# A change to a kernel

A Trainium2 kernel in raw Bass. Each change is traced through the code before it is run; then its result is given, and at the end why.

## The inputs

From the reference program:

~~~python
kernel_name = 'mk_conv_seq_d2_conv_nchw64_d1e6c0'
~~~

The reference program's inputs, by name, type and shape:

~~~text
x: float32 [16, 64, 128, 128]
L0_conv_lpf: float32 [7]
L1_conv_fg_w1: float32 [16, 64]
L1_conv_fg_w2: float32 [64, 16]
L1_conv_q_w: float32 [64, 64]
L1_conv_q_b: float32 [64]
L1_conv_sr1_w: float32 [64, 64, 8, 8]
L1_conv_sr1_b: float32 [64]
L1_conv_ln1_g: float32 [64]
L1_conv_ln1_b: float32 [64]
L1_conv_kv1_w: float32 [64, 128]
L1_conv_kv1_b: float32 [128]
L1_conv_sr2_w: float32 [64, 64, 16, 16]
L1_conv_sr2_b: float32 [64]
L1_conv_ln2_g: float32 [64]
L1_conv_ln2_b: float32 [64]
L1_conv_kv2_w: float32 [64, 128]
L1_conv_kv2_b: float32 [128]
L1_conv_dw_w: float32 [64, 1, 3, 3]
L1_conv_proj_w: float32 [64, 64]
L1_conv_proj_b: float32 [64]
~~~

## The kernel

This version passes the check below. Parts that the changes do not touch are left out, as marked.

~~~python
from contextlib import ExitStack
import numpy as np
import concourse.bass as bass
from concourse import mybir
F32 = mybir.dt.float32
BF16 = mybir.dt.bfloat16
ALU = mybir.AluOpType
ACT = mybir.ActivationFunctionType
AX = mybir.AxisListType
B, C, S = 16, 64, 128
NPIX = S * S
HALF = NPIX // 2
RANK = NPIX // 2
KH = 65
STEPS = 26
WAITS = 4
AHEAD = 2
WEIGHS = (2, 4, 7)
STAGES = {(0, 2): (1, 0, 6), (0, 6): (1, 1, 6), (1, 4): (1, 2, 6), (1, 9): (1, 3, 7),
          **{(8 * g - 12 + j, 9): (g, j, 7) for g in (2, 3) for j in range(4)}}
LOADS = {u: 2 if u == 2 else 4 * u - 8 for u in range(2, 8)}
NP = 3
CUTS = [HALF * i // NP for i in range(NP + 1)]
MIDS = [a + int(0.46 * (b - a)) for a, b in zip(CUTS, CUTS[1:])]
SIGNED = sum(b - m for m, b in zip(MIDS, CUTS[1:]))
FEWER = 2.0 * (RANK - SIGNED)
P = C // 2
MID = 5
BIG = 2.0 ** 100
SMALL = {}
# ... lines 31 to 39 left out
NSMALL = _off
SIGNALS = (
    "up_ps t1 tm yw_ps yr dn_ps vt tr_ps vv vr z_ps zz xr ru_ps rt rw_ps ry rd_ps rb mw_ps my mb mv_ps mq mz_ps mzz zcl zst0 zst1 zst2 zst3 zad "
    "md_v md_p md_cv md_ca md_r md_fs md_g md_lift md_raise md_ta md_tb md_got md_mm md_row md_end "
    "f_ps s1 re_ps im_ps sq im sqi mag sqt mz mt_ps mgt h_ps gelu g_ps sig "
    "av inv_ps rr xi_ps xf xt_ps xfd xfa "
# ... lines 46 to 50 left out
def program(nc, xa, xb, lev, msel, xh, small, sr1w, sr2w, out, nb=B):
    ctx = ExitStack()
    with ctx:
        def sb(name, shape, dt=F32):
            return ctx.enter_context(nc.sbuf_tensor(name, shape, dt))
        cst = sb("cst", [128, NSMALL])
        R5 = sb("R5", [128, 2048])
        R6 = sb("R6", [128, 8192])
        R1 = sb("R1", [128, 10240])
        R2 = sb("R2", [128, 8448])
        Z = sb("Z", [128, C, S])
        R4 = sb("R4", [128, 8448])
        W = sb("Wk", [128, 3072])
# ... lines 64 to 68 left out
        KST = sb("KST", [104, 4, 320], BF16)
        identb = sb("identb", [128, 128], BF16)
        pairb = sb("pairb", [128, 64], BF16)
        ps = ctx.enter_context(nc.psum_tensor("ps", [128, 8, 512], F32))
        def c(name, rows=128):
            o, w = SMALL[name]
            return cst[0:rows, o:o + w]
        xc = R6[:, :]
        junk = R5[:, 0:1024].bitcast(BF16)
        junka = R5[:, 1024:2048].bitcast(BF16)
        MF = [R5[:, 256 * i:256 * i + 256].bitcast(BF16) for i in range(2)]
        TF = [R5[:, 512 + 512 * i:1024 + 512 * i] for i in range(2)]
        dg = W[0:64, 2560:2624]
        XH = [(R4, R2)[k // 4][:, o:o + 1024].rearrange("p (c w) -> p c w", c=8)
              for k, o in enumerate([0, 1024, 2048, 3072, 4352, 5376, 6400, 7424])]
        SP = R1[:, 0:2 * C * KH].rearrange("p (c s k) -> p c s k", c=C, s=2)
        MAG = R4[:, 0:66 * C].rearrange("p (k c) -> p k c", c=C)
        GATE = R4[:, 66 * C:132 * C].rearrange("p (c k) -> p c k", c=C)
        MAGT = R2[:, 0:33 * 128]
        HID = R2[:, 33 * 128:33 * 128 + 1152]
        XF = R2[:, 0:S * C].rearrange("p (w c) -> p w c", c=C)
        XFT = R4[:, 0:64 * S].rearrange("p (v h) -> p v h", h=S)
        PB = R1[:, :].rearrange("p (b k n) -> p b k n", b=2, k=10)
        T1 = [R1[:, 532 * i:532 * i + 532].rearrange("p (h c n) -> p h c n", h=2, c=2) for i in range(2)]
        Y = [R1[:, 1064 + 1024 * i:2088 + 1024 * i].rearrange("p (j n) -> p j n", j=2) for i in range(2)]
        VT = [R1[:, 3112 + 512 * i:3624 + 512 * i] for i in range(2)]
        V = [R1[:, 4136 + 1024 * i:5160 + 1024 * i].rearrange("p (h g n) -> p h g n", h=2, g=4) for i in range(2)]
        XR = R4[:, 4224:4320].rearrange("p (g w) -> p g w", w=6)
        T1R = R4[0:96, 4320:4581]
        YR = R4[0:80, 4581:4842]
        RB = [R4[:, 4842 + 192 * i:5034 + 192 * i].rearrange("p (h g w) -> p h g w", h=2, w=6) for i in range(2)]
        T1M = [R4[:, 5226 + 80 * i:5306 + 80 * i].rearrange("p (g y) -> p g y", y=MID) for i in range(2)]
        YM = R4[:, 5386:5546].rearrange("p (j n) -> p j n", j=2)
        BD = R4[0:80, 5546:5626].rearrange("p (g y) -> p g y", y=MID)
        VM = R4[0:80, 5626:5754]
        ZM = [R4[0:96, 5754 + 128 * i:5882 + 128 * i] for i in range(2)]
        ZS = R1[:, 6184:8232].rearrange("p (g w) -> p g w", g=16)
        SQR = [W[:, 260 * i:260 * i + 260].rearrange("p (g k) -> p g k", g=4) for i in range(2)]
        SQI = [W[:, 520 + 260 * i:780 + 260 * i].rearrange("p (g k) -> p g k", g=4) for i in range(2)]
        S1 = [W[:, 1040 + 520 * i:1560 + 520 * i].rearrange("p (g h k) -> p g h k", g=4, h=2) for i in range(2)]
        GG = [W[:, 520 * i:520 * i + 520].rearrange("p (g s k) -> p g s k", g=4, s=2) for i in range(2)]
        RR = [W[:, 1040 + 512 * i:1552 + 512 * i] for i in range(2)]
        XS, XQ, XN, KK = (R2[0:64, 320 * i:320 * i + 320] for i in range(4))
        VS = R2[0:64, 1280:1664]
        KS = R2[0:64, 1664:2144].bitcast(BF16).rearrange("p (l k) -> p l k", l=3)
        VX = R2[:, 2944:3328].rearrange("p (b k) -> p b k", b=12)
        XP = R2[:, 2944:3264]
        VP1 = R2[0:64, 2144:2468].rearrange("p (a b) -> p a b", a=18)
        VP2 = R2[0:64, 2468:2568].rearrange("p (a b) -> p a b", a=10)
        QL = [R2[:, 3328:4352].bitcast(BF16), R2[:, 0:1024].bitcast(BF16)]
        TAP1 = R1[:, 0:2048].rearrange("p (t o) -> p t o", o=64)
        TAP2 = R1[:, 2048:10240].rearrange("p (t o) -> p t o", o=64)
        QH = [R5[:, 0:1024].bitcast(BF16), R4[:, 0:1024].bitcast(BF16)]
        QM = [R5[:, 1024:2048].bitcast(BF16), R4[:, 1024:2048].bitcast(BF16)]
        QS = [R6[0:104, 4096 * i:4096 * i + 4096].bitcast(BF16)
              .rearrange("p (h n) -> p h n", h=4) for i in range(2)]
        QS.append(R2[0:104, 4352:8448].bitcast(BF16).rearrange("p (h n) -> p h n", h=4))
        MX = [R2[:, 2576 + 16 * i:2592 + 16 * i].rearrange("p (a b) -> p a b", a=4) for i in range(2)]
        M8 = [R2[:, 2608 + 16 * i:2624 + 16 * i].bitcast(BF16).rearrange("p (a b c) -> p a b c", a=4, c=2)
              for i in range(2)]
        RD = [R2[:, 2640 + 16 * i:2656 + 16 * i] for i in range(2)]
        MR = [W[0:8, 2560 + 256 * i:2816 + 256 * i].bitcast(BF16) for i in range(2)]
        OR = [W[:, 512 * i:512 * i + 512] for i in range(2)]
        ON = W[:, 1024:1280]
        OX = W[:, 1280:1536]
        RS = [W[:, 1536 + 512 * i:2048 + 512 * i] for i in range(2)]
        (up_ps, t1, tm, yw_ps, yr, dn_ps, vt, tr_ps, vv, vr, z_ps, zz, xr, ru_ps, rt, rw_ps, ry, rd_ps, rb,
# ... lines 136 to 142 left out
         *in_xh, in_c, stored) = signals = [ctx.enter_context(nc.semaphore(n)) for n in SIGNALS]
# ... lines 144 to 146 left out
        NU = 8
        NT = 4 * NU
        o9, _ = SMALL["dw"]
        segs = ((0, 256, "1", VP1, 16), (256, 320, "2", VP2, 8))
        lo, cnt, gg, hi = st[:, 0:1], st[:, 80:88], st[:, 9:10], st[:, 11:12]
        pm, other, hs = st[:, 12:14], st[:, 14:16], st[:, 16:16 + STEPS + 1]
        mm, mids, lift, uu = st[:, 64:80], st[:, 46:48], st[:, 48:49], st[:, 10:11]
        m1 = st[:, 50:54]
        def P0(n, rows=128):
            return ps[0:rows, 7, 496:496 + n]
        class Bank7:
            def __init__(self):
                self.reader, self.asked = None, 0
            def free(self, e):
                if self.reader:
                    e.wait_ge(*self.reader)
            def ask(self):
                self.asked += 1
                self.reader = (md_g, self.asked)
        def pe_median(e, b7):
            for _ in range(4):
                yield
            e.wait_ge(md_v, 1)
            b7.free(e)
            e.matmul(P0(1), lhsT=c("swap"), rhs=pm[:, 0:1], start=True, stop=True).then_inc(md_p, 1)
            b7.ask()
            for k in range(STEPS):
                for _ in range(NP):
                    yield
                e.wait_ge(md_cv, NP * (k + 1))
                e.wait_ge(md_ca, NP * (k + 1))
                b7.free(e)
                e.matmul(P0(2 * NP), lhsT=c("pair"), rhs=cnt[:, 0:2 * NP], start=True, stop=False)
                e.matmul(P0(NP), lhsT=c("pair"), rhs=cnt[:, 0:NP], start=False, stop=True).then_inc(md_p, 1)
                b7.ask()
            for i in range(17):
                if i < 16:
                    e.wait_ge(md_ta, i + 1)
                    b7.free(e)
                    for q in range(4):
                        j = q % 2
                        op = e.matmul(ps[64 * j:64 * j + 64, 7, 336:464], lhsT=pairb[:, :], rhs=MF[i % 2][:, 128 * q:128 * q + 128],
                                      start=i == 0 and q < 2, stop=i == 15 and q > 1)
                    op.then_inc(md_fs, 1)
                yield
                if i > 0:
                    yield
            b7.reader = (md_r, 1)
            b7.free(e)
            e.matmul(P0(1), lhsT=c("pair"), rhs=cnt[:, 0:1], start=True, stop=True).then_inc(md_p, 1)
            b7.ask()
# ... lines 198 to 200 left out
            b7.ask()
            yield
            e.wait_ge(md_row, 2)
            b7.free(e)
            e.matmul(P0(1, 64), lhsT=row[0:1, 0:64], rhs=ones[0:1, 0:1], start=True, stop=True).then_inc(md_p, 1)
            b7.ask()
            yield
            e.wait_ge(md_row, 3)
            b7.free(e)
            e.matmul(ps[:, 7, 448:512], lhsT=ones[:, :], rhs=dg, start=True, stop=True).then_inc(md_p, 1)
        def act_median(e):
            for _ in range(4):
                yield
            for k in range(STEPS):
                mid = mids[:, k % 2:k % 2 + 1]
                e.wait_ge(md_v, 2 + k)
                for i in range(NP):
                    o1, o2 = MIDS[i], CUTS[i + 1]
                    if k or i:
                        e.wait_ge(md_ca, NP * k + i)
                    e.activation(junka[:, 0:o2 - o1], xc[:, o1:o2], ACT.Sign, bias=mid, scale=-1.0,
                                 accum_out=cnt[:, NP + i:NP + i + 1]).then_inc(md_ca, 1)
                    yield
            for _ in range(33 + 2):
                yield
        def pool_median(e):
            for _ in range(4):
                yield
            for k in range(STEPS):
                mid = mids[:, k % 2:k % 2 + 1]
                for _ in range(NP):
                    yield
                e.wait_ge(md_g, 2 + k)
                if k:
                    e.wait_ge(md_raise, k)
                e.tensor_scalar(lift, gg, FEWER, BIG, ALU.is_lt, ALU.mult).then_inc(md_lift, 1)
                e.wait_ge(md_lift, 2 * k + 1)
                e.tensor_tensor(lift, lift, mid, ALU.add).then_inc(md_lift, 1)
            for i in range(17):
                if i < 16:
                    e.wait_ge(md_ta, i + 1)
                    if i > 1:
                        e.wait_ge(md_mm, i - 1)
                    e.tensor_tensor(TF[i % 2], MF[i % 2], xc[:, 512 * i:512 * i + 512], ALU.add).then_inc(md_tb, 1)
                yield
                if i > 0:
                    yield
            yield
            yield
        def dve_median(e, halves):
            for k in range(4):
                if halves[k // 2] is not None and k % 2 == 0:
                    e.wait_ge(halves[k // 2], 32)
                e.tensor_reduce(m1[:, k:k + 1], xc[:, 2048 * k:2048 * k + 2048], axis=AX.X, op=ALU.max,
                                apply_absolute_value=True).then_inc(md_got, 1)
                yield
            e.wait_ge(md_got, 4)
            e.tensor_reduce(pm[:, 0:1], m1, axis=AX.X, op=ALU.max).then_inc(md_v, 1)
# ... lines 259 to 261 left out
            e.wait_ge(md_g, 1)
            e.tensor_tensor(hi, other[:, 0:1], pm[:, 0:1], ALU.max).then_inc(md_got, 1)
            e.wait_ge(md_got, 5)
            e.tensor_scalar(hs, c("halves"), hi, None, ALU.mult).then_inc(md_v, 1)
            for k in range(STEPS):
                mid, then = mids[:, k % 2:k % 2 + 1], mids[:, (k + 1) % 2:(k + 1) % 2 + 1]
                e.wait_ge(md_v, 2 + k)
                for i in range(NP):
                    o0, o1 = CUTS[i], MIDS[i]
                    if k or i:
                        e.wait_ge(md_cv, NP * k + i)
                    e.tensor_scalar(junk[:, 0:o1 - o0], xc[:, o0:o1], mid, None, ALU.is_le, ALU.add,
                                    accum_out=cnt[:, i:i + 1]).then_inc(md_cv, 1)
                    if i == 1 and k:
                        e.wait_ge(md_lift, 2 * k)
                        e.tensor_tensor(hi, hi, lift, ALU.min).then_inc(md_raise, 1)
                    yield
                e.wait_ge(md_p, 2 + k)
                e.tensor_reduce(gg, P0(2 * NP), axis=AX.X, op=ALU.add).then_inc(md_g, 1)
                if k < STEPS - 1:
                    e.wait_ge(md_g, 2 + k)
                    e.tensor_scalar(uu, gg, FEWER, hs[:, k + 1:k + 2], ALU.is_lt, ALU.mult).then_inc(md_got, 1)
                    e.wait_ge(md_got, 6 + k)
                    e.scalar_tensor_tensor(then, uu, hs[:, k + 2:k + 3], mid, ALU.subtract, ALU.add).then_inc(md_v, 1)
            e.wait_ge(md_lift, 2 * STEPS)
            e.tensor_tensor(hi, hi, lift, ALU.min).then_inc(md_v, 1)
            e.wait_ge(md_v, STEPS + 2)
            for i in range(17):
                if i < 16:
                    if i > 1:
                        e.wait_ge(md_tb, i - 1)
                        e.wait_ge(md_fs, i - 1)
                    e.tensor_scalar(MF[i % 2], xc[:, 512 * i:512 * i + 512], hi, BIG, ALU.is_le, ALU.mult).then_inc(md_ta, 1)
                yield
                if i > 0:
                    e.wait_ge(md_tb, i)
                    e.tensor_reduce(mm[:, i - 1:i], TF[(i - 1) % 2], axis=AX.X, op=ALU.min).then_inc(md_mm, 1)
                    yield
            e.wait_ge(md_fs, 16)
            e.tensor_reduce(cnt[:, 0:1], ps[:, 7, 336:464], axis=AX.X, op=ALU.add).then_inc(md_r, 1)
            e.wait_ge(md_mm, 16)
            e.tensor_reduce(pm[:, 0:1], mm, axis=AX.X, op=ALU.min).then_inc(md_row, 1)
            e.wait_ge(md_p, STEPS + 2)
            e.tensor_scalar(gg, P0(1), (RANK + 0.5) * BIG, None, ALU.is_ge).then_inc(md_g, 1)
            e.wait_ge(md_p, STEPS + 3)
            e.tensor_copy(row[:, :], ps[0:1, 7, 384:512]).then_inc(md_g, 1)
            e.wait_ge(md_g, STEPS + 3)
            e.tensor_tensor(row[:, 0:64], row[:, 0:64], row[:, 64:128], ALU.min).then_inc(md_row, 1)
            yield
            v2, q = st[0:64, 44:45], st[0:64, 45:46]
            e.wait_ge(md_p, STEPS + 4)
            e.tensor_tensor(v2, P0(1, 64), hi[0:64], ALU.subtract).then_inc(md_g, 1)
            e.tensor_scalar(gg[0:64], gg[0:64], -0.5, 0.5, ALU.mult, ALU.add).then_inc(md_got, 1)
            e.wait_ge(md_got, STEPS + 5)
            e.tensor_tensor(v2, v2, gg[0:64], ALU.mult).then_inc(md_got, 1)
            e.wait_ge(md_got, STEPS + 6)
            e.tensor_tensor(q, v2, hi[0:64], ALU.add).then_inc(md_got, 1)
            e.wait_ge(md_got, STEPS + 7)
            e.tensor_scalar(q, q, -1.0, 0.0, ALU.mult, ALU.max).then_inc(md_got, 1)
            e.wait_ge(md_got, STEPS + 8)
            e.tensor_scalar(dg, c("ident", 64)[:, 0:64], q, None, ALU.mult).then_inc(md_row, 1)
            yield
            e.wait_ge(md_p, STEPS + 5)
            e.tensor_copy(sB[:, :], ps[:, 7, 448:512]).then_inc(md_end, 1)
        def load_next(e, it, half):
            src = (xa, xb)[half][bass.ds(it, 1), :, :, :].rearrange("a c t n -> (a t) c n")
            for t in range(2):
                e.dma_start(xc[64 * t:64 * t + 64, 4096 * half:4096 * half + 4096], src[t, :, :]).then_inc(in_xc[half], 16)
        def load_image(e, it, k):
            xr_ = xh[bass.ds(it, 1), :, :].rearrange("a h n -> (a h) n")
            e.dma_start(XH[k].rearrange("p c w -> p (c w)"), xr_[:, 1024 * k:1024 * k + 1024]).then_inc(in_xh[k], 16)
        def add_median(e, k):
            e.tensor_tensor(XH[k], XH[k], sB[:, 8 * k:8 * k + 8].unsqueeze(2).to_broadcast([128, 8, 128]), ALU.add)
        def load_unit(e, u, a=0, b=24):
            g, par, k = u // 2, u % 2, u % 3
            e.wait_ge(ql, 4 * g + 4)
            if u >= 3:
                e.wait_ge(sc_ps, 40 * (u - 2))
            for n in range(a, b):
                r, h = n // 4, n % 4
                r0 = 64 * par + 16 * h
                e.dma_start(QS[k][16 * r:16 * r + 16, h, :],
                            (QH, QH, QH, QM, QM, QL)[r][g == 2][r0:r0 + 16, :]).then_inc(in_qs[k], 16)
        def loaded(u):
            return 16 * 24 * (u // 3 + 1)
        def free_levels(e, g):
            for u in {1: (0, 1), 3: (2, 3)}.get(g, ()):
                e.wait_ge(in_qs[u % 3], loaded(u))
        def tensor(e):
            b7 = Bank7()
            med = pe_median(e, b7)
            def slot(n):
                for _ in range(n):
                    next(med, None)
            def rest_up(b):
                e.wait_ge(xr, b + 1)
                b7.free(e)
                e.matmul(ps[0:96, 7, 0:261], lhsT=XR.rearrange("p g w -> p (g w)"), rhs=ut[:, 0:261],
                         start=True, stop=True).then_inc(ru_ps, 1)
                b7.reader = (rt, b + 1)
            def rest_across(b):
                b7.free(e)
                e.wait_ge(rt, b + 1)
                e.matmul(ps[0:80, 7, 0:261], lhsT=c("ur", 96), rhs=T1R, start=True, stop=True).then_inc(rw_ps, 1)
                b7.reader = (ry, b + 1)
            def rest_down(b):
                b7.free(e)
                e.wait_ge(ry, b + 1)
                for h in range(2):
                    op = e.matmul(ps[:, 7, 96 * h:96 * h + 96], lhsT=YR[:, 133 * h:133 * h + 128], rhs=c("dbd", 80),
                                  start=True, stop=True)
                op.then_inc(rd_ps, 1)
                b7.reader = (rb, b + 1)
            def mid_up(b):
                b7.free(e)
                e.wait_ge(tm, 8 * b + 8)
                for j in range(2):
                    op = e.matmul(ps[:, 7, 80 * j:80 * j + 80], lhsT=ut[:, 133 * j:133 * j + 128],
                                  rhs=T1M[b % 2].rearrange("p g y -> p (g y)"), start=True, stop=True)
                op.then_inc(mw_ps, 1)
                b7.reader = (my, b + 1)
            def mid_across(b):
                b7.free(e)
                e.wait_ge(my, b + 1)
                e.wait_ge(mb, b + 1)
                e.matmul(ps[0:80, 7, 0:128], lhsT=BD.rearrange("p g y -> p (g y)"), rhs=c("dxr", 80), start=True, stop=False)
                for j in range(2):
                    op = e.matmul(ps[0:80, 7, 64 * j:64 * j + 64], lhsT=YM[:, j, :], rhs=c(f"d{j}"), start=False, stop=j == 1)
                op.then_inc(mv_ps, 1)
                b7.reader = (mq, b + 1)
            def mid_down(b):
                b7.free(e)
                e.wait_ge(mq, b + 1)
                e.matmul(ps[0:96, 7, 0:128], lhsT=c("dbz", 80), rhs=VM, start=True, stop=True).then_inc(mz_ps, 1)
                b7.reader = (mzz, b + 1)
# ... lines 397 to 507 left out
            for grp in range(9):
# ... lines 509 to 519 left out
                op.then_inc(g_ps, 1)
                slot(1 if grp % 3 else 0)
            for n in range(18):
                m = n - 1
# ... lines 524 to 537 left out
                m = n - 2
                if 0 <= m:
                    k = m % 2
                    e.wait_ge(rr, m + 1)
                    if m > 1:
                        e.wait_ge(xf, m - 1)
                    else:
                        e.wait_ge(sig, 9)
                    e.matmul(ps[:, 2 + k, :], lhsT=c("edft"), rhs=RR[k], start=True, stop=True).then_inc(xi_ps, 1)
                slot(2)
            e.wait_ge(xf, 16)
            for grp in range(16):
                k = grp % 4
                if grp > 3:
                    if k % 2:
                        e.wait_ge(xfa, grp // 4 * 2 - 1 + k // 2)
                    else:
                        e.wait_ge(xfd, grp // 4 * 2 - 1 + k // 2)
                for i in range(4):
                    v = 4 * grp + i
                    op = e.transpose(ps[:, k, 128 * i:128 * i + 128], XF[:, 2 * v:2 * v + 2, :].rearrange("p w c -> p (w c)"),
                                     c("ident"))
                op.then_inc(xt_ps, 1)
                slot(1 if grp % 4 == 3 else 0)
            b6, b7 = [(xfd, 8)], [(md_end, 1)]
            def stage(g, j, bk):
                v0 = 16 * g + 4 * j
                bank = b7 if bk == 7 else b6
                e.wait_ge(*bank[0])
                if g == 0:
                    e.wait_ge(xfa, 8)
                e.matmul(ps[:, bk, :], lhsT=c("qw"), rhs=XFT[:, v0:v0 + 4, :], start=True, stop=True).then_inc(q_ps, 1)
                bank[0] = (qr, 4 * g + j + 1)
            def conv2(part):
                for x in range(32 * part, 32 * part + 32):
                    i, j, r = x // 8, x % 8, 64 * (x % 2)
                    if x in (0, 33, 65):
                        e.wait_ge(in_w2[x // 32], 16)
                    op = e.matmul(ps[r:r + 64, 1, 0:64].rearrange("p (a b) -> p a b", a=8), lhsT=TAP2[:, x, :],
                                  rhs=XFT[:, j::8, i::16], start=x < 2, stop=x >= 126)
                    if x == 127:
                        op.then_inc(c2_ps, 1)
            stage(0, 0, 6)
            e.wait_ge(in_w1, 16)
            e.wait_ge(xfd, 8)
            e.wait_ge(xfa, 8)
            for n in range(32):
                i, j, r = n // 4, n % 4, 64 * (n % 2)
                op = e.matmul(ps[r:r + 64, 0, 0:256].rearrange("p (a b) -> p a b", a=16), lhsT=TAP1[:, n, :],
                              rhs=XFT[:, j::4, i::8], start=n < 2, stop=n >= 30)
            op.then_inc(c1_ps, 1)
            for j in range(1, 4):
                stage(0, j, 6)
                conv2(j - 1)
            conv2(3)
            e.wait_ge(kd, 2)
            e.wait_ge(ka, 1)
            e.matmul(ps[0:64, 2, 0:320], lhsT=c("pair")[:, 0:64], rhs=XP, start=True, stop=True).then_inc(kp, 1)
            e.wait_ge(kd, 3)
            e.matmul(ps[0:64, 0, 0:320], lhsT=c("ones64", 64), rhs=XS[:, :], start=True, stop=True).then_inc(kp, 1)
            e.wait_ge(kd, 5)
# ... lines 599 to 614 left out
            def maxima(u, s4, i):
                g, h0, blk_, bq = 32 * u + 8 * s4 + i, 2 * (i % 2), i // 2, i % 2
                if i == 0 and s4 == 0:
                    e.wait_ge(in_qs[u % 3], loaded(u))
                if g > 1:
                    e.wait_ge(mx, g - 1)
                for r in range(2):
                    q = QS[u % 3][0:96, h0 + r, 512 * s4 + 128 * blk_:512 * s4 + 128 * blk_ + 128]
                    op = e.matmul(ps[:, 2 + 2 * bq + r, 0:320], lhsT=q, rhs=KST[0:96, h0 + r, :], start=True, stop=True)
                op.then_inc(mx_ps, 1)
            def lay_max(t):
                pb = ps[:, 6, 0:256].bitcast(BF16)
                e.wait_ge(m8, 2 * t + 2)
                e.wait_ge(*b6[0])
                for i in range(4):
                    op = e.transpose(pb[0:8, 128 * i:128 * i + 128], M8[t % 2][:, i, :, :].rearrange("p a b -> p (a b)"),
                                     identb[:, :])
                op.then_inc(lay_ps, 1)
                b6[0] = (mr, t + 1)
# ... lines 634 to 649 left out
            def values():
                e.wait_ge(kg, 35)
                for i in range(3):
                    op = e.transpose(ps[:, 7, 64 * i:64 * i + 64], VS[:, 128 * i:128 * i + 128], c("ident", 64)[:, 0:64])
                op.then_inc(va_ps, 1)
                b7[0] = (vx, 1)
# ... lines 656 to 669 left out
            def denominators(t):
                e.wait_ge(ou, t + 1)
                e.wait_ge(*b6[0])
                for i in range(4):
                    op = e.transpose(ps[:, 6, 128 * i:128 * i + 128], OR[t % 2][:, 128 * i:128 * i + 128], c("ident"))
                op.then_inc(den_ps, 1)
                b6[0] = (on, t + 1)
            def turn_back(t):
                e.wait_ge(on, t + 1)
                e.wait_ge(*b6[0])
                for i in range(2):
                    op = e.transpose(ps[:, 6, 128 * i:128 * i + 128], ON[:, 128 * i:128 * i + 128], c("ident"))
                op.then_inc(ot_ps, 1)
                b6[0] = (ox, t + 1)
            def project_out(t):
                e.wait_ge(ox, t + 1)
                for i in range(2):
                    op = e.matmul(ps[:, 6, 128 * i:128 * i + 128], lhsT=OX[:, 128 * i:128 * i + 128], rhs=c("pw"),
                                  start=True, stop=True)
                op.then_inc(po_ps, 1)
                b6[0] = (zo, t + 1)
# ... lines 691 to 716 left out
        def vector(e):
            med = dve_median(e, [None, in_xc[1]])
            def slot(n):
                for _ in range(n):
                    next(med, None)
# ... lines 722 to 765 left out
            for n in range(17):
                slot(1)
                if n < 16:
                    k = n % 2
# ... lines 770 to 781 left out
            for grp in range(9):
# ... lines 783 to 786 left out
                e.tensor_copy(MAGT[:, 512 * grp:512 * grp + 128 * np_], ps[:, 5 + grp % 2, 0:128 * np_]).then_inc(mgt, 1)
                slot(1 if grp % 3 else 0)
            for grp in range(12):
                slot(1)
            for n in range(18):
                if n < 16:
                    k, s4 = n % 2, slice(4 * n, 4 * n + 4)
                    if n == 0:
                        e.wait_ge(sig, 9)
                        e.wait_ge(mag, 16)
                        e.wait_ge(im, 16)
                    if n > 1:
                        e.wait_ge(inv_ps, n - 1)
                    e.tensor_tensor(GG[k], SP[:, s4, :, :], GATE[:, s4, 0:65].unsqueeze(2).to_broadcast([128, 4, 2, 65]),
                                    ALU.mult).then_inc(av, 1)
                slot(1)
                m = n - 2
                if 0 <= m:
                    e.wait_ge(xi_ps, m + 1)
                    e.tensor_tensor(XF[:, :, 4 * m:4 * m + 4].rearrange("p w g -> p g w"),
                                    ps[:, 2 + m % 2, :].rearrange("p (g w) -> p g w", g=4), Z[:, 4 * m:4 * m + 4, :],
                                    ALU.add).then_inc(xf, 1)
                slot(1)
            for grp in range(0, 16, 2):
                e.wait_ge(xt_ps, grp + 1)
                if grp == 0:
                    e.wait_ge(av, 16)
                e.tensor_copy(XFT[:, 4 * grp:4 * grp + 4, :],
                              ps[:, grp % 4, :].rearrange("p (v h) -> p v h", h=S)).then_inc(xfd, 1)
                slot(1 if grp % 4 == 2 else 0)
            def stage(g, j, bk):
                o = 512 * j
                e.wait_ge(qh, 4 * g + j + 1)
                if 4 * g + j > 1:
                    e.wait_ge(ql, 4 * g + j - 1)
                e.scalar_tensor_tensor(RS[j % 2], ps[:, bk, :], c("qb"), QH[g == 2][:, o:o + 512],
                                       ALU.add, ALU.subtract).then_inc(qr, 1)
            for j in range(4):
                stage(0, j, 6)
                zj = Z[:, :, 32 * j:32 * j + 32]
                if j == 0:
                    e.wait_ge(xf, 16)
                e.tensor_tensor(zj, zj, c("pb").unsqueeze(2).to_broadcast([128, C, 32]), ALU.add).then_inc(zb, 1)
            e.wait_ge(xt_ps, 16)
            e.memset(R2[0:64, 2144:2568], 0.0).then_inc(kd, 1)
            e.wait_ge(c2_ps, 1)
            e.tensor_copy(XP[:, 256:320], ps[:, 1, 0:64]).then_inc(kd, 1)
            e.wait_ge(kp, 1)
            e.tensor_scalar(XS[:, 0:256], ps[0:64, 2, 0:256], c("sr1b", 64), None, ALU.add)
            e.tensor_scalar(XS[:, 256:320], ps[0:64, 2, 256:320], c("sr2b", 64), None, ALU.add).then_inc(kd, 1)
            e.wait_ge(kp, 2)
            e.tensor_tensor(XS[:, :], XS[:, :], ps[0:64, 0, 0:320], ALU.subtract).then_inc(kd, 1)
            e.wait_ge(kd, 4)
            e.tensor_tensor(XQ[:, :], XS[:, :], XS[:, :], ALU.mult).then_inc(kd, 1)
            e.wait_ge(kp, 3)
            e.tensor_scalar(XQ[:, :], ps[0:64, 1, 0:320], 1e-5, None, ALU.add).then_inc(kd, 1)
            e.wait_ge(ka, 2)
            e.reciprocal(XQ[:, :], XQ[:, :]).then_inc(kd, 1)
            e.wait_ge(kd, 7)
            e.tensor_tensor(XN[:, :], XS[:, :], XQ[:, :], ALU.mult).then_inc(kd, 1)
            e.wait_ge(kd, 8)
            for s0, s1_, n, vp, w in segs:
                op = e.tensor_scalar(XN[:, s0:s1_], XN[:, s0:s1_], c(f"ln{n}g", 64), c(f"ln{n}b", 64), ALU.mult, ALU.add)
            op.then_inc(kd, 1)
            for i, (s0, s1_, n, vp, w) in enumerate(segs):
# ... lines 852 to 862 left out
            def maxima(u, s4, i):
                g, h0, blk_, bq = 32 * u + 8 * s4 + i, 2 * (i % 2), i // 2, i % 2
                e.wait_ge(mx_ps, g + 1)
                e.tensor_reduce(MX[(4 * u + s4) % 2][:, blk_, h0:h0 + 2], ps[:, 2 + 2 * bq:4 + 2 * bq, 0:320],
                                axis=AX.X, op=ALU.max).then_inc(mx, 1)
            def split_max(t):
                k = t % 2
                e.wait_ge(mx, 8 * t + 8)
                if t > 1:
                    e.wait_ge(lay_ps, t - 1)
                e.tensor_copy(M8[k][:, :, :, 0], MX[k]).then_inc(m8, 1)
                e.wait_ge(m8, 2 * t + 1)
                e.tensor_tensor(M8[k][:, :, :, 1], MX[k], M8[k][:, :, :, 0], ALU.subtract).then_inc(m8, 1)
# ... lines 876 to 891 left out
            def denominators(t):
                heads = ps[:, 6, :].rearrange("p (a d) -> p a d", a=16)
                e.wait_ge(den_ps, t + 1)
                e.reciprocal(RD[t % 2], heads[:, :, 16]).then_inc(rc, 1)
                if t:
                    e.wait_ge(ot_ps, t)
                e.wait_ge(rc, t + 1)
                e.tensor_tensor(ON.rearrange("p (a d) -> p a d", a=16), heads[:, :, 0:16],
                                RD[t % 2].unsqueeze(2).to_broadcast([128, 16, 16]), ALU.mult).then_inc(on, 1)
            def project_out(t):
                u, s4 = t // 4, t % 4
                w0 = 2 * (16 * (u // 2) + 4 * s4) + u % 2
                zo_ = Z[:, :, w0:w0 + 7:2]
                e.wait_ge(po_ps, t + 1)
                if t == 0:
                    e.wait_ge(zb, 4)
                e.tensor_tensor(zo_, ps[:, 6, 0:256].rearrange("p (w c) -> p c w", w=4), zo_, ALU.add).then_inc(zo, 1)
            for t in range(AHEAD):
                for i in range(8):
# ... lines 911 to 928 left out
        def scalar(e):
            med = act_median(e)
            def slot(n):
                for _ in range(n):
                    next(med, None)
# ... lines 934 to 1011 left out
            def stage(g, j, bk):
                o = 512 * j
                e.wait_ge(q_ps, 4 * g + j + 1)
                if j == 0:
                    free_levels(e, g)
                e.activation(QH[g == 2][:, o:o + 512], ps[:, bk, :], ACT.Identity, bias=c("qb")).then_inc(qh, 1)
# ... lines 1018 to 1032 left out
            def lay_max(t):
                pb = ps[:, 6, 0:256].bitcast(BF16)
                e.wait_ge(lay_ps, t + 1)
                if t > 1:
                    e.wait_ge(in_m[t % 2], 16 * (t // 2))
                e.activation(MR[t % 2], pb[0:8, :], ACT.Copy).then_inc(mr, 1)
# ... lines 1039 to 1063 left out
        def gpsimd(e):
            med = pool_median(e)
            def slot(n):
                for _ in range(n):
                    next(med, None)
            def gather(b):
                if b:
                    e.wait_ge(ru_ps, b)
                for i in range(2):
                    op = e.tensor_copy(XR[:, 8 * i:8 * i + 8, :], XH[2 * b + i][:, :, 61:67])
                op.then_inc(xr, 1)
            e.memset(ZS, 0.0).then_inc(zcl, 1)
            gather(0)
            for n in range(P + 5):
                if n < P:
                    b, o = n // 8, 2 * (n % 8)
                    e.wait_ge(t1, n + 1)
                    if b > 1 and o == 0:
                        e.wait_ge(mw_ps, b - 1)
                    e.tensor_tensor(T1M[b % 2][:, o:o + 2, :], T1[n % 2][:, 0, :, 128:133], T1[n % 2][:, 1, :, 128:133],
                                    ALU.add).then_inc(tm, 1)
                    if o == 14 and b < 3:
                        gather(b + 1)
                slot(1 if n > 1 else 0)
                if n < P and n % 8 == 2:
                    b = n // 8
# ... lines 1090 to 1092 left out
                    e.tensor_tensor(BD, c("bdm", 80).rearrange("p (g y) -> p g y", y=MID),
                                    YR[:, 128:133].unsqueeze(1).to_broadcast([80, 16, MID]), ALU.mult).then_inc(mb, 1)
                m = n - 3
                if 0 <= m < P:
# ... lines 1097 to 1099 left out
                    part = V[gq % 2][:, :, o:o + 2, 61:67]
                    e.tensor_tensor(part, part, RB[b % 2][:, :, 2 * (m % 8):2 * (m % 8) + 2, :], ALU.add).then_inc(vr, 1)
                if n >= 12 and n % 8 > 3:
                    b, i = n // 8 - 1, n % 8 - 4
                    e.wait_ge(zst[b], 96)
                    e.wait_ge(zz, 4 * b + 4)
                    for q in range(i, i + 1 if b < 3 else 4):
                        rows = Z[:, 16 * b + 4 * q:16 * b + 4 * q + 4, :]
                        e.tensor_tensor(rows, rows, ZS[:, 4 * q:4 * q + 4, :], ALU.add).then_inc(zad, 1)
                slot(1 if n >= P or n % 4 == 0 < n else 0)
            for n in range(17):
                slot(1)
                m = n - 1
                if m >= 0:
                    k = m % 2
                    e.wait_ge(im, m + 1)
                    e.tensor_tensor(SQI[k], SP[:, 4 * m:4 * m + 4, 1, :], SP[:, 4 * m:4 * m + 4, 1, :], ALU.mult).then_inc(sqi, 1)
                    e.wait_ge(sqi, m + 1)
                    e.wait_ge(sq, m + 1)
                    e.tensor_tensor(MAG[:, 0:65, 4 * m:4 * m + 4].rearrange("p k g -> p g k"), SQR[k], SQI[k],
                                    ALU.add).then_inc(mag, 1)
            slot(18)
            for _ in med:
                pass
            def stage(g, j, bk):
                o = 512 * j
                mid, low = QM[g == 2][:, o:o + 512], QL[g == 2][:, o:o + 512]
                e.wait_ge(qr, 4 * g + j + 1)
                if j == 0:
                    free_levels(e, g)
                e.tensor_copy(mid, RS[j % 2]).then_inc(qm, 1)
                e.wait_ge(qm, 4 * g + j + 1)
                e.tensor_tensor(low, RS[j % 2], mid, ALU.subtract).then_inc(ql, 1)
# ... lines 1133 to 1136 left out
            for i, (s0, s1_, n, vp, w) in enumerate(segs):
                dst = (VS[:, 0:256] if n == "1" else VS[:, 256:320]).rearrange("p (a b) -> p a b", a=w)
                for t9 in range(9):
                    dx, dy = t9 // 3, t9 % 3
                    sc = cst[0:64, o9 + 3 * dy + dx:o9 + 3 * dy + dx + 1]
                    part = (XS, XN)[t9 % 2][:, 0:w * w].rearrange("p (a b) -> p a b", a=w) if t9 else dst
                    e.tensor_scalar(part, vp[:, dx:dx + w, dy:dy + w], sc, None, ALU.mult).then_inc(kg, 1)
                    steps += 1
                    if t9:
                        e.wait_ge(kg, steps)
                        e.tensor_tensor(dst, dst, part, ALU.add).then_inc(kg, 1)
                        steps += 1
                        if t9 < 8:
# ... lines 1150 to 1152 left out
            for t in range(NT + 2):
                u, s4 = t // 4, t % 4
                live, prev = t < NT, 0 <= t - 1 < NT
                for w in range(10):
                    if (t, w) in STAGES:
                        stage(*STAGES[t, w])
                    if w == 9 and live and u == 7:
                        for k in (2 * s4, 2 * s4 + 1):
                            e.wait_ge(in_xh[k], 16)
                            add_median(e, k)
        def sync(e, it):
            load_next(e, it, 1)
            for b in range(4):
                e.wait_ge(zad, 4 * b) if b else e.wait_ge(zcl, 1)
                e.wait_ge(mzz, b + 1)
                for z in range(6):
                    e.dma_start(ZS[61 + z:62 + z, :, :], ZM[b % 2][16 * z:16 * z + 16, :]).then_inc(zst[b], 16)
            e.wait_ge(av, 8)
            e.dma_start(TAP1[:, :, :], sr1w).then_inc(in_w1, 16)
            e.dma_start(TAP2[:, 0:33, :], sr2w[:, 0:33, :]).then_inc(in_w2[0], 16)
            e.wait_ge(av, 16)
            e.dma_start(TAP2[:, 33:65, :], sr2w[:, 33:65, :]).then_inc(in_w2[1], 16)
            e.dma_start(TAP2[:, 65:128, :], sr2w[:, 65:128, :]).then_inc(in_w2[2], 16)
            e.wait_ge(md_end, 1)
            load_unit(e, 0)
            load_unit(e, 1)
            def lay_max(t):
                u, s4 = t // 4, t % 4
                e.wait_ge(mr, t + 1)
                if u >= 3:
                    e.wait_ge(sc_ps, 40 * (u - 2))
                e.dma_start(QS[u % 3][96:104, :, 512 * s4:512 * s4 + 512],
                            MR[t % 2].unsqueeze(1).to_broadcast([8, 4, 512])).then_inc(in_m[t % 2], 16)
            for t in range(AHEAD):
                lay_max(t)
            for t in range(NT):
                u, s4 = t // 4, t % 4
                if t and t + AHEAD - 1 < NT:
                    lay_max(t + AHEAD - 1)
                if u == 6:
                    if s4 == 0:
                        e.wait_ge(q_ps, 16)
                        e.wait_ge(ql, 16)
                        e.wait_ge(sc_ps, 240)
                    for k in (2 * s4, 2 * s4 + 1):
                        load_image(e, it, k)
                if u == 7 and s4 == 0:
                    e.wait_ge(sc_ps, 280)
                    load_next(e, it, 0)
                for v, t0 in LOADS.items():
                    if t0 <= t < t0 + 4:
                        load_unit(e, v, 6 * (t - t0), 6 * (t - t0) + 6)
            e.wait_ge(in_xc[0], 32)
            e.wait_ge(zo, NT)
            e.sem_clear(stored)
            e.dma_start(out[bass.ds(it, 1), :, :].rearrange("a h n -> (a h) n"),
                        Z[:, :, :].rearrange("p c w -> p (c w)")).then_inc(stored, 16)
        def first_tensor(e):
            e.wait_ge(in_c, 16)
            e.wait_ge(vm, 1)
            for _ in pe_median(e, Bank7()):
                pass
        def first_vector(e):
            e.wait_ge(in_w1, 16)
            e.tensor_copy(selk[:, :, :, :].rearrange("p a b c -> p (a b c)"), R2[0:64, 0:1152])
            e.wait_ge(in_w2[0], 16)
            e.tensor_copy(KST[96:104, :, :].rearrange("p a b -> p (a b)"), R2[96:104, 2000:3280])
            e.wait_ge(in_c, 16)
            e.tensor_copy(identb[:, :], c("ident"))
            e.tensor_copy(pairb[:, :], c("pair")[:, 0:64])
            e.memset(ones[:, :], 1.0).then_inc(vm, 1)
            e.memset(st[:, 60:61], 0.0).then_inc(stored, 16)
            for _ in dve_median(e, in_xc):
                pass
        def first_scalar(e):
            e.wait_ge(in_xc[0], 32)
            e.wait_ge(in_xc[1], 32)
            for _ in act_median(e):
                pass
        def first_gpsimd(e):
            e.wait_ge(in_xc[0], 32)
            e.wait_ge(in_xc[1], 32)
            for _ in pool_median(e):
                pass
            e.wait_ge(md_end, 1)
            for k in range(8):
                e.wait_ge(in_xh[k], 16)
                add_median(e, k)
        def first_sync(e):
            e.dma_start(cst[:, :], small).then_inc(in_c, 16)
            e.dma_start(R2[0:64, 0:1152], lev).then_inc(in_w1, 16)
            e.dma_start(R2[96:104, 2000:3280], msel).then_inc(in_w2[0], 16)
            load_next(e, B - 2, 0)
            load_next(e, B - 1, 1)
            for k in range(8):
                load_image(e, B - 1, k)
            e.wait_ge(md_end, 1)
            e.sem_clear(in_xc[0])
            load_next(e, B - 1, 0)
            e.wait_ge(in_xc[0], 32)
        cleared = range(signals[0].num, stored.num)
        with nc.Block() as blk:
            blk.sync(first_sync)
            blk.gpsimd(first_gpsimd)
            blk.scalar(first_scalar)
            blk.vector(first_vector)
            blk.tensor(first_tensor)
        nc.sync.sem_clear(cleared)
        nc.all_engine_barrier()
        with nc.Fori(0, nb) as it:
            with nc.Block() as blk:
                blk.sync(lambda e: sync(e, it))
                blk.gpsimd(gpsimd)
                blk.scalar(scalar)
                blk.vector(vector)
                blk.tensor(tensor)
            nc.sync.sem_clear(cleared)
            nc.all_engine_barrier()
        nc.sync.wait_ge(stored, 16)
def host_layout(inp):
    g = {k[8:] if k.startswith("L") else k: np.asarray(v) for k, v in inp.items()}
    sm = np.zeros((128, NSMALL), np.float32)
    def put(name, a, r0=0):
        o, w = SMALL[name]
        sm[r0:r0 + a.shape[0], o:o + a.shape[1]] = a
# ... lines 1278 to 1290 left out
    put("halves", np.tile(2.0 ** (1 - np.arange(STEPS + 1)), (128, 1)))
# ... lines 1292 to 1328 left out
    put("qb", np.tile(g["q_b"], 2).reshape(128, 1))
# ... lines 1330 to 1336 left out
    put("pb", np.tile(g["proj_b"], (128, 1)))
    def taps(w, k):
        return np.ascontiguousarray(w.reshape(64, 64, k, k // 2, 2).transpose(4, 1, 2, 3, 0).reshape(128, k * k // 2, 64))
# ... lines 1340 to 1351 left out
def kernel(**inputs):
    import concourse.bacc as _bacc
    from concourse.bass_utils import run_bass_kernel_spmd as _run
    nc = _bacc.Bacc("TRN2", target_bir_lowering=False, num_devices=1)
    arrays = host_layout(inputs)
    args = [nc.dram_tensor(k, a.shape, F32, kind="ExternalInput").ap() for k, a in arrays.items()]
    args.append(nc.dram_tensor("out_dram", (B, S, C * S), F32, kind="ExternalOutput").ap())
    program(nc, *args)
    r = _run(nc, [arrays], core_ids=[0])
    return np.ascontiguousarray(r.results[0]["out_dram"].reshape(B, S, C, S).transpose(0, 2, 1, 3))
~~~

## The check

Each version is built for the chip and then run in the instruction-level simulator with its race detector on. The run must end, and the outputs must be finite and agree with the reference within bounds. A version can fail by a data race, a semaphore race, a deadlock, NaN or inf, wrong values, a read of memory that it has not written, or a refusal by the build. The simulator fills memory that was never written with NaN and refuses most reads of bytes that still belong to an earlier tile. The race detector takes semaphore waits and drains, with what follows from them, as order. Queue order serves between TensorE's matmuls and transposes, except in the row-tile case below; on another engine it does not order a compute instruction's write after an earlier compute instruction's read, whatever the distance. It also counts as data races, when nothing orders them, two engines on one PSUM bank and 32-partition quadrant, reads included; two matmuls from different row tiles of one tiling mode into one bank and quadrant; and two Pool instructions in which different Q7 cores both read or both write the same 16 partitions, the cores being counted from each operand's start partition. A wait on an engine's compute instruction covers its earlier compute instructions. Most reads of SBUF or PSUM bytes last written under another tensor's name are refused, padding included.

## Change 1, to the kernel above

~~~diff
--- before.py
+++ after.py
@@ -76,8 +76,8 @@
         xc = R6[:, :]
         junk = R5[:, 0:1024].bitcast(BF16)
         junka = R5[:, 1024:2048].bitcast(BF16)
-        MF = [R5[:, 256 * i:256 * i + 256].bitcast(BF16) for i in range(2)]
-        TF = [R5[:, 512 + 512 * i:1024 + 512 * i] for i in range(2)]
+        MF = [R5[:, 256 * i:256 * i + 256].bitcast(BF16) for i in range(3)]
+        TF = [R5[:, 768 + 512 * i:1280 + 512 * i] for i in range(2)]
         dg = W[0:64, 2560:2624]
         XH = [(R4, R2)[k // 4][:, o:o + 1024].rearrange("p (c w) -> p c w", c=8)
               for k, o in enumerate([0, 1024, 2048, 3072, 4352, 5376, 6400, 7424])]
@@ -179,13 +179,15 @@
                 e.matmul(P0(2 * NP), lhsT=c("pair"), rhs=cnt[:, 0:2 * NP], start=True, stop=False)
                 e.matmul(P0(NP), lhsT=c("pair"), rhs=cnt[:, 0:NP], start=False, stop=True).then_inc(md_p, 1)
                 b7.ask()
+            for _ in range(2):
+                yield
             for i in range(17):
                 if i < 16:
                     e.wait_ge(md_ta, i + 1)
                     b7.free(e)
                     for q in range(4):
                         j = q % 2
-                        op = e.matmul(ps[64 * j:64 * j + 64, 7, 336:464], lhsT=pairb[:, :], rhs=MF[i % 2][:, 128 * q:128 * q + 128],
+                        op = e.matmul(ps[64 * j:64 * j + 64, 7, 336:464], lhsT=pairb[:, :], rhs=MF[i % 3][:, 128 * q:128 * q + 128],
                                       start=i == 0 and q < 2, stop=i == 15 and q > 1)
                     op.then_inc(md_fs, 1)
                 yield
@@ -241,7 +243,7 @@
                     e.wait_ge(md_ta, i + 1)
                     if i > 1:
                         e.wait_ge(md_mm, i - 1)
-                    e.tensor_tensor(TF[i % 2], MF[i % 2], xc[:, 512 * i:512 * i + 512], ALU.add).then_inc(md_tb, 1)
+                    e.tensor_tensor(TF[i % 2], MF[i % 3], xc[:, 512 * i:512 * i + 512], ALU.add).then_inc(md_tb, 1)
                 yield
                 if i > 0:
                     yield
@@ -288,10 +290,10 @@
             e.wait_ge(md_v, STEPS + 2)
             for i in range(17):
                 if i < 16:
-                    if i > 1:
-                        e.wait_ge(md_tb, i - 1)
-                        e.wait_ge(md_fs, i - 1)
-                    e.tensor_scalar(MF[i % 2], xc[:, 512 * i:512 * i + 512], hi, BIG, ALU.is_le, ALU.mult).then_inc(md_ta, 1)
+                    if i > 2:
+                        e.wait_ge(md_tb, i - 2)
+                        e.wait_ge(md_fs, i - 2)
+                    e.tensor_scalar(MF[i % 3], xc[:, 512 * i:512 * i + 512], hi, BIG, ALU.is_le, ALU.mult).then_inc(md_ta, 1)
                 yield
                 if i > 0:
                     e.wait_ge(md_tb, i)
@@ -1072,8 +1074,8 @@
                 for i in range(2):
                     op = e.tensor_copy(XR[:, 8 * i:8 * i + 8, :], XH[2 * b + i][:, :, 61:67])
                 op.then_inc(xr, 1)
+            gather(0)
             e.memset(ZS, 0.0).then_inc(zcl, 1)
-            gather(0)
             for n in range(P + 5):
                 if n < P:
                     b, o = n // 8, 2 * (n % 8)
@@ -1259,7 +1261,7 @@
             blk.tensor(first_tensor)
         nc.sync.sem_clear(cleared)
         nc.all_engine_barrier()
-        with nc.Fori(0, nb) as it:
+        with nc.Fori(0, nb, hint_back_edge=True) as it:
             with nc.Block() as blk:
                 blk.sync(lambda e: sync(e, it))
                 blk.gpsimd(gpsimd)
~~~

### Trace

1. The diff, hunk by hunk.
 - Views: `MF` grows to three views at R5 columns 0-255, 256-511 and 512-767. `TF` moves to 768-1279 and 1280-1791.
 - `pe_median`: two bare `yield`s are added between the STEPS loop and the 17-trip tail. The matmul reads `MF[i % 3]` into PSUM bank 7, columns 336-463.
 - `pool_median`: it reads `MF[i % 3]` and writes `TF[i % 2]`.
 - `dve_median`: the waits become `md_tb, i - 2` and `md_fs, i - 2` for i > 2. The write goes to `MF[i % 3]`.
 - `gpsimd`: `gather(0)` now precedes `e.memset(ZS, 0.0)`; the semaphores are xr and zcl.
 - `Fori` gets `hint_back_edge=True`.

2. Space and overlap in R5. The end at 1792 is below 2048. `CUTS` is 0, 1365, 2730, 4096 if HALF were 8192/2, but HALF = 128*128/2 = 8192, so CUTS = 0, 2730, 5461, 8192. MIDS - CUTS is about 1255 or 1256, so junk covers about 628 fp32 columns. junka has about 1476 bf16, which is columns 1024-1761. Is Pool's TF[0] write at 1024-1279 ordered after ACT's junka write? Pool waits `md_ta`. DVE issues that after `md_v, STEPS + 2`, itself behind `md_p`, which PE issued after `e.wait_ge(md_ca, NP * (k + 1))`. The order holds. MF[2] overlaps DVE's own junk, and it is ordered by md_cv through md_p.

3. Reuse of MF over three slots. At i = 3 DVE rewrites MF[0] after md_tb >= 1 and md_fs >= 1, which are the reads of i = 0. At i = 8 it rewrites MF[2] after counts of 6, the reads of i = 5. At i = 15 it waits for 13, the reads of i = 12. Each count names the former occupant exactly. TF[i % 2] keeps `md_mm, i - 1`, and its only reader is the DVE reduce of i-2. PE waits `md_ta, i + 1` before it reads. This closes.

4. The generators are advanced by slots, so two additional yields move PE relative to the others. Yields before the tail are 4 + 26*3 = 82. The gpsimd slots are all printed. The first loop has 37 trips: `slot(1 if n > 1 else 0)` gives 35, and `n >= P or n % 4 == 0 < n` gives 5 + 7 = 12, in all 47. Then come 17, then `slot(18)`, total 82. The printed DVE parts match that last 18: the 9-group loop gives 6 and the 12-group loop gives 12. Most of the earlier slots of DVE and tensor are left out. The Pool count fixes the intended alignment, which puts the tail at advance 83, the first of the 18-trip inverse loop.

5. DVE tail by advance number. i = 0 ends at yield 83, and i takes 2i+82 and 2i+83 for i >= 1. i = 16 takes 114 and 115. Advance 116 runs `wait_ge(md_fs, 16)`, the reduces, and the waits for md_p STEPS+2 and STEPS+3, then yields. Advance 117 starts with `e.wait_ge(md_p, STEPS + 4)`. In the 18-trip loop trip n has advance 83+2n, then the XF add for m = n-2, then advance 84+2n. Advance 117 is therefore the first slot of n = 17, ahead of the add for m = 15 that makes xf reach 16.

6. PE tail before the change. i = 16 takes 114 and 115. Advance 116 issues md_p STEPS+2, and the next matmul up to STEPS+3 (its lines are partly left out). Advance 117 issues STEPS+4 after `md_row, 2`. With `slot(2)` per trip, advances 117 and 118 are in n = 17, ahead of `e.wait_ge(xf, 16)`. DVE's advance 117 is met by PE's 117.

7. PE tail after the change. Yields 83 and 84 are the new ones, and i = 0 runs at 85. Trip i takes 2i+84 and 2i+85, so i = 16 takes 116 and 117. Advance 118 issues STEPS+2 and STEPS+3. Advance 119 holds `e.wait_ge(md_row, 2)` and the matmul for STEPS+4.

8. Do the middle trips stand the delay? DVE at advance 2i+82 needs md_fs i-2, made by PE trip i-3 at advance 2i+78. Before, it was trip i-2, at 2i+78 as well. The middle has the same slack, and the third MF slot accounts for it. At the tail's start, DVE's i = 3 at 88 needs PE's 85. Clear there.

9. Does DVE's advance 116 get through? It sits in n = 16 after the add of m = 14, so xf = 15 is issued. It waits for md_fs 16 from PE's advance 114 and for md_p from PE's 118, in PE's n = 17. There PE first waits `rr, 16` and, for m = 15, `e.wait_ge(xf, m - 1)` = 14. xf 14 was issued earlier. rr depends on inv_ps and on av 16, and DVE's av for n = 15 is already issued. The lines that increment rr are left out; the DVE loop is printed and has none. PE reaches 118, its free of bank 7 on md_r 1 is met, and advance 116 completes.

10. The next wait pair. DVE moves to n = 17, has no av work, and takes advance 117: it waits for md_p STEPS+4. PE has used 117 and 118, leaves the loop and meets `e.wait_ge(xf, 16)`. Its advance 119 comes only with `slot(1 if grp % 4 == 3 else 0)` at grp = 3, after that wait. xf is 15, and the 16th increment is DVE's add for m = 15, which lies behind DVE's blocked advance 117. PE waits for DVE's xf 16 and DVE waits for PE's md_p STEPS+4. Each engine issues its own stream in order, so neither can pass.

11. Could another engine raise xf or md_p? In the printed lines xf is incremented only by that DVE add, and md_p only by `pe_median`. ACT and Pool have no part in either. The first block runs `pe_median` with a plain `for`, so the added yields cost nothing there. The cycle is in the first trip of `Fori`.

12. The swap in gpsimd. The memset writes ZS in R1 6184-8231, and the gather reads XH and writes XR in R4. They share no bytes. sync's DMA into ZS still waits `zcl, 1`, and the tensor engine's `rest_up` still waits `xr, b + 1` on the gather. Pool's later ZS reads wait zst, whose DMAs follow zcl. No order was resting on xr covering the memset in the printed lines.

13. `hint_back_edge=True` is a builder keyword of the loop. The Trainium skill does not say whether it is accepted. It touches no operand or semaphore.

14. Weighing. The buffer rotation, the R5 layout and the swap hold. The two added yields push PE's STEPS+4 matmul past `wait_ge(xf, 16)` while DVE holds back the last xf for it. That depends on no timing. It depends on the unseen earlier slots of PE and DVE matching Pool's 82, which the printed counts support. The forecast is a hang in the first loop trip, with a small remainder for a different hidden slot count or a refused keyword.

Verdict before the run: it deadlocks (chance of passing: 7 in 100).

### Result

The version deadlocked.

~~~text
DeadlockException: Deadlock detected!
simulate(): machine quiescent with 57 timeline(s) still parked — deadlock:
  core 0 I-1307: parked on SemWait { wait: SyncWait { sync_type: semaphore, id: 146, ant_name: Some("md_end"), wait_mode: sem_ge_imm, wait_value: Some(1), wait_reg: None }, receive_overhead_ns: 0 }
  core 0 I-2164: parked on SemWait { wait: SyncWait { sync_type: semaphore, id: 173, ant_name: Some("qr"), wait_mode: sem_ge_imm, wait_value: Some(1), wait_reg: None }, receive_overhead_ns: 35 }
  core 0 I-2888: parked on SemWait { wait: SyncWait { sync_type: semaphore, id: 168, ant_name: Some("xt_ps"), wait_mode: sem_ge_imm, wait_value: Some(2), wait_reg: None }, receive_overhead_ns: 4 }
[cut]
~~~

## Trying a fix

Steps 9 and 10 found it. The cut message fits: `xt_ps` 2, `md_end` 1 and `qr` 1 all lie behind PE's `wait_ge(xf, 16)`. Dropping PE's idle trip 16 takes back two yields, so STEPS + 4 returns to advance 117 while the folds keep their delay.

~~~diff
--- before.py
+++ after.py
@@ -182,5 +182,5 @@
             for _ in range(2):
                 yield
-            for i in range(17):
+            for i in range(16):
                 if i < 16:
                     e.wait_ge(md_ta, i + 1)
~~~

PE now yields 2 + 1 + 2 * 15 = 33 times, the count before the change. Fold 15 is issued at advance 114, so md_fs reaches 16 before DVE's advance 116; STEPS + 2 falls at 116 and STEPS + 4 at 117, ahead of the xf wait. Only trip 16 goes, which issued no matmul. Remaining risk is a left-out use of R5 or a race that the deadlock hid; both look unlikely. Chance of passing: 90 in 100.

The patched version passed the check.

The run confirms that the cycle is gone and that the hunks kept beside it pass together; none was tested alone, and the patched version was not run on a chip. The patch cures the fault: the last matmuls return to their advances, with no wait added. It gives up only an idle trip; views, swap and fold delay stay. Dropping the two added `yield`s would also do, but would give up the delay. The advance numbers rest on left-out slots.

## Why change 1 failed

The deciding rule comes from the code: a wait holds what follows in its engine's stream, and a generator's matmul is issued only when its engine takes that advance. Before the change, PE's generator yielded as often as DVE's up to the last matmuls, so each stood ahead of the `xf` wait. A chip would hang too (not run); the debugging page of the Trainium skill lists unsatisfiable semaphore waits as a cause.

The trace in hindsight. Steps 7 and 10 decided it, and both hold. Step 4 took PE's and DVE's earlier slot counts from Pool's because most of those lines are left out, and step 6 placed STEPS+3 in left-out lines; the pass after two yields were taken back supports both. Step 13's doubt is settled: the build accepted `hint_back_edge=True`. The patched version leaves the `gather(0)` swap and three-slot `MF` in place, so steps 3 and 12 stand for the check.

To carry over. When one of several paired generators, each interleaved into its own engine's stream, gains a `yield`, number the advances on each engine through to the generator's end, and check that no engine waits on the generator ahead of an increment the partner needs before its matching advance.
